# A change to a kernel

A Trainium2 kernel in raw Bass. Each change is traced through the code before it is run; then its result is given, and at the end why.

## The inputs

From the reference program:

~~~python
kernel_name = 'mk_cond_resid_d2_seqx_r4_0ffcd6'
_drawn_inputs = setup_inputs
def setup_inputs(seed: int=0):
    np.random.seed(seed)
    _w = jnp.asarray
    def _rec_inputs():
        import jax
        import jax.numpy as jnp
        _rk = jax.random.key(seed)
        x = -0.000125 + 0.9999 * jax.random.normal(jax.random.fold_in(_rk, 1), (128, 64, 1024), jnp.float32)
        _lenS = 64 - jax.random.randint(jax.random.fold_in(_rk, 7), (128,), 0, max(1, 64 // 4) + 1, jnp.int32)
        _lenS2 = 64 - jax.random.randint(jax.random.fold_in(_rk, 8), (128,), 0, max(1, 64 // 4) + 1, jnp.int32)
        itok_B_3_7 = jax.random.randint(jax.random.fold_in(_rk, 11), (128,), 3, 8, jnp.int32)
        itok_B_0_15 = jax.random.randint(jax.random.fold_in(_rk, 12), (128,), 0, 16, jnp.int32)
        return (x, itok_B_3_7, itok_B_0_15)
    x, itok_B_3_7, itok_B_0_15 = _rec_inputs()
    def _L0_cond_setup():
        import jax, jax.numpy as jnp
        import numpy as np
        RANK = 16
        ALPHA = 16.0
        SCALING = ALPHA / RANK
        N_ADAPTERS = 8
        IN_F = 1024
        OUT_F = 1024
        BATCH = 4
        SEQ = 512
        key = jax.random.key(seed)
        kx, ka, kb, ki = jax.random.split(key, 4)
        x = jax.random.normal(kx, (BATCH, SEQ, IN_F), dtype=jnp.float32)
        A = jax.random.normal(ka, (N_ADAPTERS, OUT_F, RANK), dtype=jnp.float32) * 0.02
        B = jax.random.normal(kb, (N_ADAPTERS, RANK, IN_F), dtype=jnp.float32) * 0.02
        adapter_ids = jax.random.randint(ki, (BATCH,), 0, N_ADAPTERS, dtype=jnp.int32)
        return {'x': x, 'A': A, 'B': B, 'adapter_ids': adapter_ids}
    _L0_cond_all = _L0_cond_setup()
    _L0_cond_in = {k: v for k, v in _L0_cond_all.items() if k in ('A', 'B')}
    del _L0_cond_all
    def _L1_cond_setup():
        import jax, jax.numpy as jnp
        import numpy as np
        NUM_CONDITIONS = 16
        IN_CH = 64
        OUT_CH = 64
        B = 64
        T = 1024
        key = jax.random.key(seed)
        k_x, k_w, k_c = jax.random.split(key, 3)
        x = jax.random.normal(k_x, (B, IN_CH, T), dtype=jnp.float32)
        bound = float(np.sqrt(6.0 / IN_CH))
        weights = jax.random.uniform(k_w, (NUM_CONDITIONS, IN_CH, OUT_CH), dtype=jnp.float32, minval=-bound, maxval=bound)
        condition = jax.random.randint(k_c, (B,), 0, NUM_CONDITIONS, dtype=jnp.int64)
        return {'x': x, 'weights': weights, 'condition': condition}
    _L1_cond_all = _L1_cond_setup()
    _L1_cond_in = {k: v for k, v in _L1_cond_all.items() if k in ('weights',)}
    del _L1_cond_all
    return {'x': x, 'itok_B_3_7': itok_B_3_7, 'itok_B_0_15': itok_B_0_15, 'L0_cond_A': _L0_cond_in['A'], 'L0_cond_B': _L0_cond_in['B'], 'L1_cond_weights': _L1_cond_in['weights']}
def setup_inputs(seed=0):
    import zlib
    import numpy as np
    out = dict(_drawn_inputs(seed))
    spreads = {}
    factors = {}
    for name, (base, spread) in spreads.items():
        noise = np.random.default_rng([zlib.crc32(name.encode()), seed]).standard_normal(out[name].shape)
        drawn = base * np.exp(spread * noise) if base else spread * noise
        out[name] = jnp.asarray(drawn.astype(out[name].dtype))
    for name, factor in factors.items():
        out[name] = (out[name] * factor).astype(out[name].dtype)
    return out
~~~

## The kernel

This version passes the check below.

~~~python
from contextlib import ExitStack
import concourse.bass as bass
from concourse import mybir
ALU = mybir.AluOpType
F32 = mybir.dt.float32
F32R = mybir.dt.float32r
I32 = mybir.dt.int32
P = 128
PAIR = 2
RING = 4
BANK = 512
SLOTS = 4
TILE_COLS = 32
def cond_resid_kernel(nc, x, adapter_id, mix_id, lora_a, lora_b, mix_w, ident, low_rows, slot_part,
                      chunk_rows, out):
    batches, C, T = x.shape
    adapters, _, R = lora_a.shape
    mixes = mix_w.shape[0]
    pairs = batches // PAIR
    K = T // P
    H = T // BANK
    KH = K // H
    AH = adapters // H
    PART = P // PAIR
    assert C == PART and adapters * R == P and PAIR * SLOTS * R == P and PAIR * R == TILE_COLS
    assert pairs % RING == 0 and H == 2
    x_dram = x.rearrange("(n b) c t -> n (b c) t", b=PAIR)
    out_dram = out.rearrange("(n b) c t -> n (b c) t", b=PAIR)
    with ExitStack() as ctx:
        def sb(name, shape, dt=F32):
            return ctx.enter_context(nc.sbuf_tensor(name, shape, dt))
        def psum(name, shape):
            return ctx.enter_context(nc.psum_tensor(name, shape, F32))
        def sem(name):
            return ctx.enter_context(nc.semaphore(name))
        PICK_A, PICK_B, PICK_W = range(3)
        ids_ahead = (0, 2, 2)
        ids_kind = (0, 0, 1)
        ids_top = (adapters, mixes)
        ids_raw = sb("ids_raw", [1, 2, batches], I32)
        unread = sb("unread", [1, 1])
        idle_rows = sb("idle_rows", [P, BANK], mybir.dt.bfloat16)
        ids = sb("ids", [1, 2, batches], I32)
        identity = sb("identity", [P, P])
        low_sb = sb("low_sb", [P, 1])
        slot_sb = sb("slot_sb", [P, 2, P])
        chunk_sb = sb("chunk_sb", [P, K])
        pick_chunk = sb("pick_chunk", [P, K, 2, P], F32R)
        a_turned = sb("a_turned", [P, 2, T], F32R)
        a_rows = sb("a_rows", [P, adapters, K, R])
        b_rows = sb("b_rows", [P, T])
        b_table = sb("b_table", [P, K, adapters, R])
        a_table = sb("a_table", [P, adapters, T], F32R)
        w_full = sb("w_full", [P, mixes, C])
        x_sb = sb("x_sb", [P, RING, T])
        x_hi = sb("x_hi", [P, RING, T], F32R)
        x_lo = sb("x_lo", [P, RING, T], F32R)
        x_t = sb("x_t", [P, 2, K, P])
        b_pair = sb("b_pair", [P, 2, K, PAIR, R])
        w_pair = sb("w_pair", [P, 2, P])
        w_pair_parts = sb("w_pair_parts", [P, 2, 2, P], F32R)
        a_pair = sb("a_pair", [P, 2, T], F32R)
        bx_t = sb("bx_t", [P, P])
        bx_sum = sb("bx_sum", [P, PAIR, R])
        bx = sb("bx", [P, P])
        v_hi = sb("v_hi", [P, P], F32R)
        v_pair = sb("v_pair", [P, 2, P], F32R)
        y_sb = sb("y_sb", [P, RING, T])
        ps_xt = psum("ps_xt", [P, 2, BANK])
        ps_out = psum("ps_out", [P, 2, H, BANK])
        ps_bx = psum("ps_bx", [P, BANK])
        ps_sv = psum("ps_sv", [P, 2, P])
        ps_s, ps_v = ps_sv[:, 0, :], ps_sv[:, 1, :]
        consts_loaded = sem("consts_loaded")
        ids_loaded = sem("ids_loaded")
        identity_loaded = sem("identity_loaded")
        slots_loaded = sem("slots_loaded")
        idle_ready = sem("idle_ready")
        ids_ready = sem("ids_ready")
        a_loaded = sem("a_loaded")
        b_loaded = sem("b_loaded")
        w_loaded = sem("w_loaded")
        zeroed = sem("zeroed")
        bt_turned = sem("bt_turned")
        bt_copied = sem("bt_copied")
        chunks_ready = sem("chunks_ready")
        at_turned = sem("at_turned")
        at_high = sem("at_high")
        at_low = sem("at_low")
        at_spread = sem("at_spread")
        at_copied = [sem("at_copied_act"), sem("at_copied_dve")]
        w_table = sem("w_table")
        x_loaded = [sem(f"x_loaded{s}") for s in range(RING)]
        xt_turned = sem("xt_turned")
        xt_copied = sem("xt_copied")
        bx_summed = sem("bx_summed")
        bxt_copied = sem("bxt_copied")
        bx_turned = sem("bx_turned")
        bx_added = sem("bx_added")
        bx_spread = sem("bx_spread")
        v_made = sem("v_made")
        v_high = sem("v_high")
        v_split = sem("v_split")
        x_high = sem("x_high")
        x_low = sem("x_low")
        b_picked = sem("b_picked")
        w_picked = sem("w_picked")
        w_high = sem("w_high")
        w_split = sem("w_split")
        a_picked = sem("a_picked")
        w_used = sem("w_used")
        out_summed = sem("out_summed")
        y_copied = sem("y_copied")
        y_stored = [sem(f"y_stored{s}") for s in range(RING)]
        block = ctx.enter_context(nc.Block())
        def spread_bank(g):
            return ps_out[:, g // H % 2, g % H, :]
        def a_table_part(g):
            k, h = g // H, g % H
            return a_table[:, h * AH:(h + 1) * AH, :].rearrange("p n (o k) -> p k n o", k=K)[:, k, :, :]
        SPREAD_FIRST = 3 * H * K // 4
        def past(eng, semaphore, count):
            if not isinstance(count, int) or count > 0:
                eng.wait_ge(semaphore, count)
        def turn_steps(eng, step, turn, s):
            ids_of = {}
            def picked(user, t):
                if user not in ids_of:
                    ids_of[user] = turn_ids(eng, user, turn, s)
                return ids_of[user][t]
            for t in range(s, RING):
                step(turn, t, picked)
        def lead_in(eng, step, ahead):
            turn_steps(eng, step, -1, RING - ahead)
        def turns(eng, step, first=1):
            for turn in range(first):
                turn_steps(eng, step, turn, 0)
            with eng.Fori(first, pairs // RING - 1) as turn:
                turn_steps(eng, step, turn, 0)
            turn_steps(eng, step, pairs // RING - 1, 0)
        def exists(turn, s):
            return not isinstance(turn, int) or 0 <= turn * RING + s < pairs
        def turn_ids(eng, user, turn, s):
            first = turn * RING + s + ids_ahead[user]
            steps = range(s, RING)
            if isinstance(turn, int):
                steps = [t for t in steps if exists(turn, t + ids_ahead[user])]
                first = turn * RING + min(steps, default=0) + ids_ahead[user]
            if not steps:
                return {}
            _, values = nc.values_load_multi_w_load_instructions(
                ids[0:1, ids_kind[user], bass.ds(first * PAIR, PAIR * len(steps))], engines=[eng.engine], min_val=0,
                max_val=ids_top[ids_kind[user]] - 1, skip_runtime_bounds_check_because="the ids were clamped to the table")
            return {t: values[PAIR * i:PAIR * (i + 1)] for i, t in enumerate(steps)}
        @block.sync
        def _(sp):
            sp.dma_start(identity[:], ident).then_inc(identity_loaded, 16)
            sp.dma_start(a_rows[:].rearrange("p n k r -> p n (k r)"),
                         lora_a.rearrange("n (p k) r -> p n (k r)", k=K)).then_inc(a_loaded, 16)
            sp.dma_start(b_rows[:], lora_b.rearrange("n r i -> (n r) i")).then_inc(b_loaded, 16)
            for b in range(PAIR):
                sp.dma_start(w_full[b * PART:(b + 1) * PART],
                             mix_w.rearrange("m c d -> c m d")).then_inc(w_loaded, 16)
            def load(turn, s):
                if not exists(turn, s):
                    return
                n = turn * RING + s
                past(sp, xt_turned, H * (n - RING + 1))
                past(sp, x_low, n - RING + 1)
                sp.dma_start(x_sb[:, s % RING, :], x_dram[n]).then_inc(x_loaded[s % RING], 16)
            def store(turn, s):
                if not exists(turn, s):
                    return
                n = turn * RING + s
                past(sp, y_copied, H * (n + 1))
                sp.dma_start(out_dram[n], y_sb[:, s % RING, :]).then_inc(y_stored[s % RING], 16)
            def step(turn, s, _):
                load(turn, s + 3)
                store(turn, s - 1)
            lead_in(sp, step, 3)
            turns(sp, step)
            store(pairs // RING - 1, RING - 1)
            for s in range(RING):
                sp.wait_ge(y_stored[s], 16 * pairs // RING)
        @block.gpsimd
        def _(pool):
            nc.gpsimd.memset(idle_rows[:], 0.0).then_inc(idle_ready, 1)
            nc.gpsimd.memset(w_pair[:], 0.0).then_inc(zeroed, 1)
            def step(turn, s, _):
                n = turn * RING + s + 2
                if exists(turn, s + 2):
                    past(pool, x_high, n + 1)
                    past(pool, w_used, n - RING + 1)
                    q = (s + 2) % RING
                    nc.gpsimd.tensor_tensor(x_lo[:, q, :], x_sb[:, q, :], x_hi[:, q, :].bitcast(F32),
                                            ALU.subtract).then_inc(x_low, 1)
            lead_in(pool, step, 2)
            turns(pool, step)
        @block.scalar
        def _(act):
            for dst, src in ((slot_sb, slot_part), (chunk_sb, chunk_rows)):
                act.dma_start(dst[:], src).then_inc(slots_loaded, 16)
            for kind, source in enumerate((adapter_id, mix_id)):
                act.dma_start(ids_raw[0:1, kind, :], source.rearrange("(a b) -> a b", a=1)).then_inc(ids_loaded, 16)
            act.dma_start(low_sb[:], low_rows).then_inc(consts_loaded, 16)
            act.wait_ge(identity_loaded, 16)
            nc.scalar.copy(unread[:], identity[0:1, 0:1])
            for h in range(H):
                act.wait_ge(at_turned, h + 1)
                nc.scalar.copy(a_turned[:, 0, h * BANK:(h + 1) * BANK], ps_out[:, 0, h, :]).then_inc(at_high, 1)
            for h in range(H):
                act.wait_ge(bt_turned, h + 1)
                nc.scalar.copy(b_table[:, h * KH:(h + 1) * KH].rearrange("p k n r -> p k (n r)"),
                               ps_xt[:, h, :].rearrange("p (k n) -> p k n", k=KH)).then_inc(bt_copied, 1)
            act.wait_ge(ids_ready, 2)
            act.wait_ge(w_table, PAIR)
            act.wait_ge(bt_copied, H)
            act.wait_ge(zeroed, 2)
            def pick_w(turn, s, picked):
                if not exists(turn, s):
                    return
                n = turn * RING + s
                chosen = picked(PICK_W, s - ids_ahead[PICK_W])
                past(act, v_made, n - 1)
                past(act, w_split, n - 1)
                for b in range(PAIR):
                    half = slice(b * PART, (b + 1) * PART)
                    last = nc.scalar.copy(w_pair[half, s % 2, half].rearrange("p (m d) -> p m d", m=1),
                                          w_full[half, bass.ds(chosen[b], 1), :])
                last.then_inc(w_picked, 1)
            def pick_b(turn, s, picked):
                if not exists(turn, s):
                    return
                n = turn * RING + s
                chosen = picked(PICK_B, s - ids_ahead[PICK_B])
                past(act, bx_summed, n - 1)
                for b in range(PAIR):
                    last = nc.scalar.copy(b_pair[:, s % 2, :, b, :].rearrange("p k (n r) -> p k n r", n=1),
                                          b_table[:, :, bass.ds(chosen[b], 1), :])
                last.then_inc(b_picked, 1)
            def copy_xt(turn, s, h):
                if not exists(turn, s):
                    return
                n = turn * RING + s
                past(act, xt_turned, H * n + h + 1)
                past(act, bx_summed, n - 1)
                nc.scalar.copy(x_t[:, s % 2, h * KH:(h + 1) * KH, :],
                               ps_xt[:, h, :].rearrange("p (k c) -> p k c", k=KH)).then_inc(xt_copied, 1)
            def copy_y(turn, s, h):
                if not exists(turn, s):
                    return
                n = turn * RING + s
                past(act, out_summed, H * n + h + 1)
                past(act, y_stored[s % RING], 16 * (turn + s // RING))
                nc.scalar.copy(y_sb[:, s % RING, h * BANK:(h + 1) * BANK],
                               ps_out[:, s % 2, h, :]).then_inc(y_copied, 1)
            def spread_bx(turn, s):
                if not exists(turn, s):
                    return
                n = turn * RING + s
                past(act, bx_added, n + 1)
                past(act, v_made, n)
                nc.scalar.copy(bx[:].rearrange("p (b q r) -> p b q r", b=PAIR, q=SLOTS),
                               bx_sum[:].rearrange("p b (q r) -> p b q r", q=1)
                               .to_broadcast([P, PAIR, SLOTS, R])).then_inc(bx_spread, 1)
            def high_v(turn, s):
                if not exists(turn, s):
                    return
                n = turn * RING + s
                past(act, v_made, n + 1)
                past(act, v_split, n)
                nc.scalar.copy(v_hi[:], ps_v).then_inc(v_high, 1)
            def step(turn, s, picked):
                copy_xt(turn, s + 1, 0)
                copy_y(turn, s - 1, 0)
                spread_bx(turn, s)
                copy_y(turn, s - 1, 1)
                copy_xt(turn, s + 1, 1)
                pick_b(turn, s + 2, picked)
                high_v(turn, s)
                pick_w(turn, s + 2, picked)
            def copy_a_table(steps):
                for g in steps:
                    act.wait_ge(at_spread, g + 1)
                    nc.scalar.copy(a_table_part(g), spread_bank(g)).then_inc(at_copied[0], 1)
            copy_a_table(range(0, SPREAD_FIRST, 2))
            lead_in(act, step, 2)
            copy_a_table(range(SPREAD_FIRST, H * K, 2))
            turns(act, step, first=2)
            for h in range(H):
                copy_y(pairs // RING - 1, RING - 1, h)
        @block.vector
        def _(dve):
            dve.wait_ge(slots_loaded, 2 * 16)
            for k in range(K):
                nc.vector.tensor_scalar(pick_chunk[:, k, :, :], slot_sb[:], chunk_sb[:, k:k + 1], None,
                                        ALU.mult).then_inc(chunks_ready, 1)
            for h in range(H):
                dve.wait_ge(at_high, h + 1)
                nc.vector.tensor_tensor(a_turned[:, 1, h * BANK:(h + 1) * BANK], ps_out[:, 0, h, :],
                                        a_turned[:, 0, h * BANK:(h + 1) * BANK].bitcast(F32),
                                        ALU.subtract).then_inc(at_low, 1)
            nc.vector.memset(ps_v, 0.0).then_inc(zeroed, 1)
            dve.wait_ge(ids_loaded, 2 * 16)
            for kind in range(2):
                nc.vector.tensor_scalar(ids[0:1, kind, :], ids_raw[0:1, kind, :], 0, ids_top[kind] - 1,
                                        ALU.max, ALU.min).then_inc(ids_ready, 1)
            def high_x(turn, s):
                if not exists(turn, s):
                    return
                n = turn * RING + s
                past(dve, x_loaded[s % RING], 16 * (turn + s // RING + 1))
                past(dve, w_used, n - RING + 1)
                nc.vector.tensor_copy(x_hi[:, s % RING, :], x_sb[:, s % RING, :]).then_inc(x_high, 1)
            def split_w(turn, s):
                if not exists(turn, s):
                    return
                n = turn * RING + s
                past(dve, w_picked, n + 1)
                past(dve, w_used, n - 1)
                hi, lo = w_pair_parts[:, s % 2, 0, :], w_pair_parts[:, s % 2, 1, :]
                nc.vector.tensor_copy(hi, w_pair[:, s % 2, :]).then_inc(w_high, 1)
                past(dve, w_high, n + 1)
                nc.vector.tensor_tensor(lo, w_pair[:, s % 2, :], hi.bitcast(F32), ALU.subtract).then_inc(w_split, 1)
            def pick_a(turn, s, picked):
                if not exists(turn, s):
                    return
                n = turn * RING + s
                chosen = picked(PICK_A, s - ids_ahead[PICK_A])
                past(dve, out_summed, H * (n - 1))
                for b in range(PAIR):
                    half = slice(b * PART, (b + 1) * PART)
                    last = nc.vector.tensor_copy(
                        a_pair[half, s % 2, :].rearrange("p (n t) -> p n t", n=1),
                        a_table[half, bass.ds(chosen[b], 1), :])
                last.then_inc(a_picked, 1)
            def split_v(turn, s):
                if not exists(turn, s):
                    return
                n = turn * RING + s
                past(dve, v_high, n + 1)
                past(dve, out_summed, H * (n - 1))
                nc.vector.scalar_tensor_tensor(out=v_pair[:, s % 2, :], in0=v_hi[:].bitcast(F32),
                                               scalar=low_sb[:, 0:1], in1=ps_v,
                                               op0=ALU.mult, op1=ALU.add).then_inc(v_split, 1)
            def copy_bxt(turn, s):
                if not exists(turn, s):
                    return
                n = turn * RING + s
                past(dve, bx_summed, n + 1)
                past(dve, bx_turned, n)
                nc.vector.tensor_copy(bx_t[:], ps_bx[:, 0:P]).then_inc(bxt_copied, 1)
            def add_tiles(turn, s):
                if not exists(turn, s):
                    return
                n = turn * RING + s
                past(dve, bx_turned, n + 1)
                past(dve, bx_spread, n)
                nc.vector.tensor_reduce(bx_sum[:].rearrange("p b r -> p (b r)"),
                                        ps_s.rearrange("p (g c) -> p c g", c=TILE_COLS),
                                        mybir.AxisListType.X, ALU.add).then_inc(bx_added, 1)
            def step(turn, s, picked):
                split_v(turn, s - 1)
                copy_bxt(turn, s)
                high_x(turn, s + 2)
                add_tiles(turn, s)
                pick_a(turn, s, picked)
                split_w(turn, s + 1)
            dve.wait_ge(w_loaded, PAIR * 16)
            for b in range(PAIR):
                half = slice(b * PART, (b + 1) * PART)
                eye = identity[half, half].rearrange("p (m c) -> p m c", m=1).to_broadcast([PART, mixes, C])
                nc.vector.tensor_tensor(w_full[half], w_full[half], eye, ALU.add).then_inc(w_table, 1)
            for s in range(2):
                high_x(0, s)
            dve.wait_ge(ids_ready, 2)
            for g in range(1, H * K, 2):
                dve.wait_ge(at_spread, g + 1)
                nc.vector.tensor_copy(a_table_part(g), spread_bank(g)).then_inc(at_copied[1], 1)
            dve.wait_ge(consts_loaded, 16)
            split_w(0, 0)
            for half in at_copied:
                dve.wait_ge(half, H * K // 2)
            turns(dve, step)
            split_v(pairs // RING - 1, RING - 1)
        @block.tensor
        def _(pe):
            def keep_clock(times):
                for _ in range(times):
                    nc.tensor.matmul(ps_bx[:], idle_rows[:, 0:P], idle_rows[:], start=True, stop=True)
            pe.wait_ge(idle_ready, 1)
            keep_clock(9)
            pe.wait_ge(identity_loaded, 16)
            pe.wait_ge(a_loaded, 16)
            for h in range(H):
                for n in range(AH):
                    last = nc.tensor.transpose(ps_out[:, 0, h, n * P:(n + 1) * P],
                                               a_rows[:, h * AH + n, :, :].rearrange("p k r -> p (k r)"),
                                               identity[:])
                last.then_inc(at_turned, 1)
            pe.wait_ge(b_loaded, 16)
            for h in range(H):
                for k in range(KH):
                    last = nc.tensor.transpose(ps_xt[:, h, k * P:(k + 1) * P],
                                               b_rows[:, (h * KH + k) * P:(h * KH + k + 1) * P], identity[:])
                last.then_inc(bt_turned, 1)
            pe.wait_ge(bt_copied, H)
            def turn_x(turn, s, h):
                if not exists(turn, s):
                    return
                n = turn * RING + s
                if h == 0:
                    past(pe, x_loaded[s % RING], 16 * (turn + s // RING + 1))
                past(pe, xt_copied, H * (n - 1) + h + 1)
                for k in range(KH):
                    at = (h * KH + k) * P
                    last = nc.tensor.transpose(ps_xt[:, h, k * P:(k + 1) * P],
                                               x_sb[:, s % RING, at:at + P], identity[:])
                last.then_inc(xt_turned, 1)
            def sum_bx(turn, s, h):
                if not exists(turn, s):
                    return
                n = turn * RING + s
                if h == 0:
                    past(pe, b_picked, n + 1)
                    past(pe, bxt_copied, n)
                past(pe, xt_copied, H * n + h + 1)
                for k in range(h * KH, (h + 1) * KH):
                    g = k % 4
                    last = nc.tensor.matmul(ps_bx[g * TILE_COLS:(g + 1) * TILE_COLS, 0:P],
                                            b_pair[:, s % 2, k, :, :].rearrange("p b r -> p (b r)"),
                                            x_t[:, s % 2, k, :], start=(h == 0), stop=(h == H - 1),
                                            tile_position=(0, g * TILE_COLS))
                if h == H - 1:
                    last.then_inc(bx_summed, 1)
            def turn_bx(turn, s):
                if not exists(turn, s):
                    return
                n = turn * RING + s
                past(pe, bxt_copied, n + 1)
                past(pe, bx_added, n)
                past(pe, v_split, n)
                nc.tensor.transpose(ps_s, bx_t[:], identity[:]).then_inc(bx_turned, 1)
            def make_v(turn, s):
                if not exists(turn, s):
                    return
                n = turn * RING + s
                past(pe, bx_spread, n + 1)
                past(pe, w_picked, n + 1)
                for b in range(PAIR):
                    half = slice(b * PART, (b + 1) * PART)
                    last = nc.tensor.matmul(ps_v[half, half], bx[:, half], w_pair[:, s % 2, half],
                                            start=True, stop=True, tile_position=(0, b * PART))
                last.then_inc(v_made, 1)
            def mix(turn, s, h):
                if not exists(turn, s):
                    return
                n = turn * RING + s
                if h == 0:
                    past(pe, w_split, n + 1)
                    past(pe, x_low, n + 1)
                past(pe, y_copied, H * (n - 2) + h + 1)
                cols = slice(h * BANK, (h + 1) * BANK)
                q = s % RING
                hi, lo = w_pair_parts[:, s % 2, 0, :], w_pair_parts[:, s % 2, 1, :]
                nc.tensor.matmul(ps_out[:, s % 2, h, :], hi, x_hi[:, q, cols], start=True, stop=False)
                nc.tensor.matmul(ps_out[:, s % 2, h, :], hi, x_lo[:, q, cols], start=False, stop=False)
                last = nc.tensor.matmul(ps_out[:, s % 2, h, :], lo, x_hi[:, q, cols], start=False, stop=False)
                if h == H - 1:
                    last.then_inc(w_used, 1)
            def add_adapter(turn, s, h):
                if not exists(turn, s):
                    return
                n = turn * RING + s
                if h == 0:
                    past(pe, v_split, n + 1)
                    past(pe, a_picked, n + 1)
                nc.tensor.matmul(ps_out[:, s % 2, h, :], v_pair[:, s % 2, :],
                                 a_pair[:, s % 2, h * BANK:(h + 1) * BANK],
                                 start=False, stop=True).then_inc(out_summed, 1)
            def step(turn, s, _):
                turn_x(turn, s + 1, 0)
                for h in range(H):
                    add_adapter(turn, s - 1, h)
                turn_bx(turn, s)
                mix(turn, s, 0)
                turn_x(turn, s + 1, 1)
                mix(turn, s, 1)
                make_v(turn, s)
                sum_bx(turn, s + 1, 0)
                sum_bx(turn, s + 1, 1)
            def spread_a(steps):
                for g in steps:
                    k, h = g // H, g % H
                    past(pe, at_copied[g % 2], g // 2 - 1)
                    for part in range(2):
                        last = nc.tensor.matmul(spread_bank(g), pick_chunk[:, k, part, :],
                                                a_turned[:, part, h * BANK:(h + 1) * BANK],
                                                start=(part == 0), stop=(part == 1))
                    last.then_inc(at_spread, 1)
            keep_clock(12)
            pe.wait_ge(chunks_ready, K)
            pe.wait_ge(at_low, H)
            spread_a(range(SPREAD_FIRST))
            for h in range(H):
                turn_x(0, 0, h)
            spread_a(range(SPREAD_FIRST, H * K))
            for h in range(H):
                sum_bx(0, 0, h)
            for half in at_copied:
                pe.wait_ge(half, H * K // 2)
            turns(pe, step)
            for h in range(H):
                add_adapter(pairs // RING - 1, RING - 1, h)
_INS = ["x", "itok_B_3_7", "itok_B_0_15", "L0_cond_A", "L0_cond_B", "L1_cond_weights"]
def kernel(**inputs):
    import numpy as _np
    import concourse.bacc as _bacc
    from concourse import mybir as _mybir
    from concourse.bass_utils import run_bass_kernel_spmd as _run
    named = {name: _np.ascontiguousarray(inputs[name]) for name in _INS}
    rank = named["L0_cond_A"].shape[2]
    row = _np.arange(P)
    slot = row // rank % SLOTS
    named["ident"] = _np.eye(P, dtype=_np.float32)
    named["low_rows"] = -(slot // 2)[:, None].astype(_np.float32)
    same_rank = row[:, None] % rank == row[None, :] % rank
    named["slot_part"] = _np.stack([same_rank & (slot[None, :] % 2 == part) for part in range(2)], 1).astype(_np.float32)
    named["chunk_rows"] = _np.repeat(_np.eye(P // rank, dtype=_np.float32), rank, axis=0)
    nc = _bacc.Bacc("TRN2", target_bir_lowering=False, num_devices=1)
    arrays, args = {}, []
    for name, a in named.items():
        arrays[f"in_{name}_dram"] = a
        args.append(nc.dram_tensor(f"in_{name}_dram", a.shape, _mybir.dt.from_np(a.dtype), kind="ExternalInput").ap())
    shape = named["x"].shape
    args.append(nc.dram_tensor("out_0_dram", shape, _mybir.dt.float32, kind="ExternalOutput").ap())
    cond_resid_kernel(nc, *args)
    r = _run(nc, [arrays], core_ids=[0])
    return r.results[0]["out_0_dram"]
~~~

## The check

Each version is built for the chip and then run in the instruction-level simulator with its race detector on. The run must end, and the outputs must be finite and agree with the reference within bounds. A version can fail by a data race, a semaphore race, a deadlock, NaN or inf, wrong values, a read of memory that it has not written, or a refusal by the build. The simulator fills memory that was never written with NaN and refuses most reads of bytes that still belong to an earlier tile.

## Change 1, to the kernel above

~~~diff
--- before.py
+++ after.py
@@ -11,8 +11,7 @@
 BANK = 512
 SLOTS = 4
 TILE_COLS = 32
-def cond_resid_kernel(nc, x, adapter_id, mix_id, lora_a, lora_b, mix_w, ident, low_rows, slot_part,
-                      chunk_rows, out):
+def cond_resid_kernel(nc, x, adapter_id, mix_id, lora_a, lora_b, mix_w, ident, masks, out):
     batches, C, T = x.shape
     adapters, _, R = lora_a.shape
     mixes = mix_w.shape[0]
@@ -21,6 +20,8 @@
     H = T // BANK
     KH = K // H
     AH = adapters // H
+    KR = KH * R
+    STEPS = H * K
     PART = P // PAIR
     assert C == PART and adapters * R == P and PAIR * SLOTS * R == P and PAIR * R == TILE_COLS
     assert pairs % RING == 0 and H == 2
@@ -42,12 +43,14 @@
         idle_rows = sb("idle_rows", [P, BANK], mybir.dt.bfloat16)
         ids = sb("ids", [1, 2, batches], I32)
         identity = sb("identity", [P, P])
-        low_sb = sb("low_sb", [P, 1])
-        slot_sb = sb("slot_sb", [P, 2, P])
-        chunk_sb = sb("chunk_sb", [P, K])
-        pick_chunk = sb("pick_chunk", [P, K, 2, P], F32R)
-        a_turned = sb("a_turned", [P, 2, T], F32R)
-        a_rows = sb("a_rows", [P, adapters, K, R])
+        masks_sb = sb("masks_sb", [P, P + KH + 1])
+        slot_mask = masks_sb[:, 0:P]
+        chunk_mask = masks_sb[:, P:P + KH]
+        low_rows = masks_sb[:, P + KH:P + KH + 1]
+        pick_chunk = sb("pick_chunk", [P, KH, P], F32R)
+        a_rows = sb("a_rows", [P, adapters, H, KR])
+        a_parts = sb("a_parts", [P, H, adapters, 2, KR], F32R)
+        a_turned = sb("a_turned", [P, H, adapters, P], F32R)
         b_rows = sb("b_rows", [P, T])
         b_table = sb("b_table", [P, K, adapters, R])
         a_table = sb("a_table", [P, adapters, T], F32R)
@@ -71,10 +74,9 @@
         ps_bx = psum("ps_bx", [P, BANK])
         ps_sv = psum("ps_sv", [P, 2, P])
         ps_s, ps_v = ps_sv[:, 0, :], ps_sv[:, 1, :]
-        consts_loaded = sem("consts_loaded")
         ids_loaded = sem("ids_loaded")
         identity_loaded = sem("identity_loaded")
-        slots_loaded = sem("slots_loaded")
+        masks_loaded = sem("masks_loaded")
         idle_ready = sem("idle_ready")
         ids_ready = sem("ids_ready")
         a_loaded = sem("a_loaded")
@@ -84,9 +86,10 @@
         bt_turned = sem("bt_turned")
         bt_copied = sem("bt_copied")
         chunks_ready = sem("chunks_ready")
+        a_high = sem("a_high")
+        a_low = sem("a_low")
         at_turned = sem("at_turned")
-        at_high = sem("at_high")
-        at_low = sem("at_low")
+        at_taken = [sem("at_taken_act"), sem("at_taken_dve")]
         at_spread = sem("at_spread")
         at_copied = [sem("at_copied_act"), sem("at_copied_dve")]
         w_table = sem("w_table")
@@ -118,7 +121,13 @@
         def a_table_part(g):
             k, h = g // H, g % H
             return a_table[:, h * AH:(h + 1) * AH, :].rearrange("p n (o k) -> p k n o", k=K)[:, k, :, :]
-        SPREAD_FIRST = 3 * H * K // 4
+        SPREAD_FIRST = 3 * STEPS // 4
+        HIGH_X_AFTER = (STEPS // 2 - 1, STEPS - 5)
+        def take_a_turned(eng, copy, h):
+            for half in range(H):
+                eng.wait_ge(at_turned, H * half + h + 1)
+                copy(a_turned[:, half, h * AH:(h + 1) * AH, :].rearrange("p n q -> p (n q)"),
+                     ps_out[:, half, h, :]).then_inc(at_taken[h], 1)
         def past(eng, semaphore, count):
             if not isinstance(count, int) or count > 0:
                 eng.wait_ge(semaphore, count)
@@ -155,7 +164,7 @@
         @block.sync
         def _(sp):
             sp.dma_start(identity[:], ident).then_inc(identity_loaded, 16)
-            sp.dma_start(a_rows[:].rearrange("p n k r -> p n (k r)"),
+            sp.dma_start(a_rows[:].rearrange("p n h k -> p n (h k)"),
                          lora_a.rearrange("n (p k) r -> p n (k r)", k=K)).then_inc(a_loaded, 16)
             sp.dma_start(b_rows[:], lora_b.rearrange("n r i -> (n r) i")).then_inc(b_loaded, 16)
             for b in range(PAIR):
@@ -186,6 +195,16 @@
         def _(pool):
             nc.gpsimd.memset(idle_rows[:], 0.0).then_inc(idle_ready, 1)
             nc.gpsimd.memset(w_pair[:], 0.0).then_inc(zeroed, 1)
+            pool.wait_ge(ids_loaded, 2 * 16)
+            for kind in range(2):
+                nc.gpsimd.tensor_scalar(ids[0:1, kind, :], ids_raw[0:1, kind, :], 0, ids_top[kind] - 1,
+                                        ALU.max, ALU.min).then_inc(ids_ready, 1)
+            pool.wait_ge(identity_loaded, 16)
+            pool.wait_ge(w_loaded, PAIR * 16)
+            for b in range(PAIR):
+                half = slice(b * PART, (b + 1) * PART)
+                eye = identity[half, half].rearrange("p (m c) -> p m c", m=1).to_broadcast([PART, mixes, C])
+                nc.gpsimd.tensor_tensor(w_full[half], w_full[half], eye, ALU.add).then_inc(w_table, 1)
             def step(turn, s, _):
                 n = turn * RING + s + 2
                 if exists(turn, s + 2):
@@ -198,24 +217,19 @@
             turns(pool, step)
         @block.scalar
         def _(act):
-            for dst, src in ((slot_sb, slot_part), (chunk_sb, chunk_rows)):
-                act.dma_start(dst[:], src).then_inc(slots_loaded, 16)
+            act.dma_start(masks_sb[:], masks).then_inc(masks_loaded, 16)
             for kind, source in enumerate((adapter_id, mix_id)):
                 act.dma_start(ids_raw[0:1, kind, :], source.rearrange("(a b) -> a b", a=1)).then_inc(ids_loaded, 16)
-            act.dma_start(low_sb[:], low_rows).then_inc(consts_loaded, 16)
-            act.wait_ge(identity_loaded, 16)
-            nc.scalar.copy(unread[:], identity[0:1, 0:1])
-            for h in range(H):
-                act.wait_ge(at_turned, h + 1)
-                nc.scalar.copy(a_turned[:, 0, h * BANK:(h + 1) * BANK], ps_out[:, 0, h, :]).then_inc(at_high, 1)
+            act.wait_ge(idle_ready, 1)
+            nc.scalar.copy(unread[:], idle_rows[0:1, 0:1])
+            act.wait_ge(a_loaded, 16)
+            for half in range(H):
+                nc.scalar.copy(a_parts[:, half, :, 0, :], a_rows[:, :, half, :]).then_inc(a_high, 1)
+            take_a_turned(act, nc.scalar.copy, 0)
             for h in range(H):
                 act.wait_ge(bt_turned, h + 1)
                 nc.scalar.copy(b_table[:, h * KH:(h + 1) * KH].rearrange("p k n r -> p k (n r)"),
                                ps_xt[:, h, :].rearrange("p (k n) -> p k n", k=KH)).then_inc(bt_copied, 1)
-            act.wait_ge(ids_ready, 2)
-            act.wait_ge(w_table, PAIR)
-            act.wait_ge(bt_copied, H)
-            act.wait_ge(zeroed, 2)
             def pick_w(turn, s, picked):
                 if not exists(turn, s):
                     return
@@ -284,27 +298,27 @@
                     act.wait_ge(at_spread, g + 1)
                     nc.scalar.copy(a_table_part(g), spread_bank(g)).then_inc(at_copied[0], 1)
             copy_a_table(range(0, SPREAD_FIRST, 2))
+            act.wait_ge(ids_ready, 2)
+            act.wait_ge(bt_copied, H)
+            act.wait_ge(w_table, PAIR)
+            act.wait_ge(zeroed, 2)
             lead_in(act, step, 2)
-            copy_a_table(range(SPREAD_FIRST, H * K, 2))
+            copy_a_table(range(SPREAD_FIRST, STEPS, 2))
             turns(act, step, first=2)
             for h in range(H):
                 copy_y(pairs // RING - 1, RING - 1, h)
         @block.vector
         def _(dve):
-            dve.wait_ge(slots_loaded, 2 * 16)
-            for k in range(K):
-                nc.vector.tensor_scalar(pick_chunk[:, k, :, :], slot_sb[:], chunk_sb[:, k:k + 1], None,
+            dve.wait_ge(masks_loaded, 16)
+            for k in range(KH):
+                nc.vector.tensor_scalar(pick_chunk[:, k, :], slot_mask, chunk_mask[:, k:k + 1], None,
                                         ALU.mult).then_inc(chunks_ready, 1)
-            for h in range(H):
-                dve.wait_ge(at_high, h + 1)
-                nc.vector.tensor_tensor(a_turned[:, 1, h * BANK:(h + 1) * BANK], ps_out[:, 0, h, :],
-                                        a_turned[:, 0, h * BANK:(h + 1) * BANK].bitcast(F32),
-                                        ALU.subtract).then_inc(at_low, 1)
             nc.vector.memset(ps_v, 0.0).then_inc(zeroed, 1)
-            dve.wait_ge(ids_loaded, 2 * 16)
-            for kind in range(2):
-                nc.vector.tensor_scalar(ids[0:1, kind, :], ids_raw[0:1, kind, :], 0, ids_top[kind] - 1,
-                                        ALU.max, ALU.min).then_inc(ids_ready, 1)
+            for half in range(H):
+                dve.wait_ge(a_high, half + 1)
+                nc.vector.tensor_tensor(a_parts[:, half, :, 1, :], a_rows[:, :, half, :],
+                                        a_parts[:, half, :, 0, :].bitcast(F32), ALU.subtract).then_inc(a_low, 1)
+            take_a_turned(dve, nc.vector.tensor_copy, 1)
             def high_x(turn, s):
                 if not exists(turn, s):
                     return
@@ -341,7 +355,7 @@
                 past(dve, v_high, n + 1)
                 past(dve, out_summed, H * (n - 1))
                 nc.vector.scalar_tensor_tensor(out=v_pair[:, s % 2, :], in0=v_hi[:].bitcast(F32),
-                                               scalar=low_sb[:, 0:1], in1=ps_v,
+                                               scalar=low_rows, in1=ps_v,
                                                op0=ALU.mult, op1=ALU.add).then_inc(v_split, 1)
             def copy_bxt(turn, s):
                 if not exists(turn, s):
@@ -366,21 +380,15 @@
                 add_tiles(turn, s)
                 pick_a(turn, s, picked)
                 split_w(turn, s + 1)
-            dve.wait_ge(w_loaded, PAIR * 16)
-            for b in range(PAIR):
-                half = slice(b * PART, (b + 1) * PART)
-                eye = identity[half, half].rearrange("p (m c) -> p m c", m=1).to_broadcast([PART, mixes, C])
-                nc.vector.tensor_tensor(w_full[half], w_full[half], eye, ALU.add).then_inc(w_table, 1)
-            for s in range(2):
-                high_x(0, s)
-            dve.wait_ge(ids_ready, 2)
-            for g in range(1, H * K, 2):
+            for g in range(1, STEPS, 2):
                 dve.wait_ge(at_spread, g + 1)
                 nc.vector.tensor_copy(a_table_part(g), spread_bank(g)).then_inc(at_copied[1], 1)
-            dve.wait_ge(consts_loaded, 16)
+                if g in HIGH_X_AFTER:
+                    high_x(0, HIGH_X_AFTER.index(g))
+            dve.wait_ge(ids_ready, 2)
             split_w(0, 0)
             for half in at_copied:
-                dve.wait_ge(half, H * K // 2)
+                dve.wait_ge(half, STEPS // 2)
             turns(dve, step)
             split_v(pairs // RING - 1, RING - 1)
         @block.tensor
@@ -389,22 +397,22 @@
                 for _ in range(times):
                     nc.tensor.matmul(ps_bx[:], idle_rows[:, 0:P], idle_rows[:], start=True, stop=True)
             pe.wait_ge(idle_ready, 1)
-            keep_clock(9)
+            keep_clock(12)
             pe.wait_ge(identity_loaded, 16)
-            pe.wait_ge(a_loaded, 16)
-            for h in range(H):
-                for n in range(AH):
-                    last = nc.tensor.transpose(ps_out[:, 0, h, n * P:(n + 1) * P],
-                                               a_rows[:, h * AH + n, :, :].rearrange("p k r -> p (k r)"),
-                                               identity[:])
-                last.then_inc(at_turned, 1)
+            for half in range(H):
+                pe.wait_ge(a_low, half + 1)
+                for h in range(H):
+                    for n in range(AH):
+                        last = nc.tensor.transpose(
+                            ps_out[:, half, h, n * P:(n + 1) * P],
+                            a_parts[:, half, h * AH + n, :, :].rearrange("p q k -> p (q k)").bitcast(F32), identity[:])
+                    last.then_inc(at_turned, 1)
             pe.wait_ge(b_loaded, 16)
             for h in range(H):
                 for k in range(KH):
                     last = nc.tensor.transpose(ps_xt[:, h, k * P:(k + 1) * P],
                                                b_rows[:, (h * KH + k) * P:(h * KH + k + 1) * P], identity[:])
                 last.then_inc(bt_turned, 1)
-            pe.wait_ge(bt_copied, H)
             def turn_x(turn, s, h):
                 if not exists(turn, s):
                     return
@@ -492,23 +500,21 @@
             def spread_a(steps):
                 for g in steps:
                     k, h = g // H, g % H
+                    pe.wait_ge(at_taken[h], H if g % (2 * H) >= H else k // KH + 1)
                     past(pe, at_copied[g % 2], g // 2 - 1)
-                    for part in range(2):
-                        last = nc.tensor.matmul(spread_bank(g), pick_chunk[:, k, part, :],
-                                                a_turned[:, part, h * BANK:(h + 1) * BANK],
-                                                start=(part == 0), stop=(part == 1))
-                    last.then_inc(at_spread, 1)
-            keep_clock(12)
-            pe.wait_ge(chunks_ready, K)
-            pe.wait_ge(at_low, H)
+                    nc.tensor.matmul(spread_bank(g), pick_chunk[:, k % KH, :],
+                                     a_turned[:, k // KH, h * AH:(h + 1) * AH, :].rearrange("p n q -> p (n q)"),
+                                     start=True, stop=True).then_inc(at_spread, 1)
+            pe.wait_ge(chunks_ready, KH)
             spread_a(range(SPREAD_FIRST))
+            pe.wait_ge(bt_copied, H)
             for h in range(H):
                 turn_x(0, 0, h)
-            spread_a(range(SPREAD_FIRST, H * K))
+            spread_a(range(SPREAD_FIRST, STEPS))
             for h in range(H):
                 sum_bx(0, 0, h)
             for half in at_copied:
-                pe.wait_ge(half, H * K // 2)
+                pe.wait_ge(half, STEPS // 2)
             turns(pe, step)
             for h in range(H):
                 add_adapter(pairs // RING - 1, RING - 1, h)
@@ -523,10 +529,12 @@
     row = _np.arange(P)
     slot = row // rank % SLOTS
     named["ident"] = _np.eye(P, dtype=_np.float32)
-    named["low_rows"] = -(slot // 2)[:, None].astype(_np.float32)
-    same_rank = row[:, None] % rank == row[None, :] % rank
-    named["slot_part"] = _np.stack([same_rank & (slot[None, :] % 2 == part) for part in range(2)], 1).astype(_np.float32)
-    named["chunk_rows"] = _np.repeat(_np.eye(P // rank, dtype=_np.float32), rank, axis=0)
+    chunks = P // (2 * rank)
+    part_rows, chunk_rows = row // (P // 2), row // rank % chunks
+    named["masks"] = _np.concatenate([
+        (row[:, None] % rank == row[None, :] % rank) & (slot[None, :] % 2 == part_rows[:, None]),
+        chunk_rows[:, None] == _np.arange(chunks)[None, :],
+        -(slot // 2)[:, None]], 1).astype(_np.float32)
     nc = _bacc.Bacc("TRN2", target_bir_lowering=False, num_devices=1)
     arrays, args = {}, []
     for name, a in named.items():
~~~

### Trace

1. Hunks in order (K=8, H=2, KH=4, AH=4, R=16, KR=64, STEPS=16).
- Signature: three constants become `masks`.
- `KR`, `STEPS` added.
- SBUF: `masks_sb` [128,133]; `pick_chunk` [P,4,P]; `a_rows` [P,8,2,64]; `a_parts` [P,2,8,2,64] F32R; `a_turned` [P,2,8,128] F32R.
- Semaphores: `masks_loaded`, `a_high`, `a_low`, `at_taken[0..1]` new; four removed.
- `SPREAD_FIRST`=12, `HIGH_X_AFTER`=(7,11), `take_a_turned` reads `ps_out[:, half, h]`.
- SP: `a_rows` view renamed.
- Pool: takes the id clamp and the `w_full += eye`.
- ACT: masks DMA, hi copy into `a_parts`, take h=0; four waits move after the first `copy_a_table`.
- DVE: 4 `pick_chunk` ops, lo subtract, take h=1, `high_x` inside the copy loop, `low_rows` view.
- PE: transposes read `a_parts` into all four `ps_out` banks; one matmul per spread step; `bt_copied` wait moves.
- Host: `masks` built.

2. Values. `a_rows[p,n,half,kk*16+r]` = A[n, 8p+4·half+kk, r]. Transposing `a_parts[:, half, n]` viewed `(q k)` gives partition j = q·64+kk·16+r, column p, with q=0 hi and q=1 lo. The mask is slot_mask[j,c] = (j%16==c%16) and (slot[c]%2 == j//64); chunk_mask[j,k'] = (j//16%4==k'). So `pick_chunk[:, k%KH]` column c has one nonzero row: q=slot[c]%2, kk=k%4, r=c%16. With half=k//4 the output is part slot%2 of A[n, 8p+k, r], and `a_table_part(g)` puts it at t=8p+k. The old two-matmul sum selected the same element. The concatenation bool, bool, int casts to float32; `-(slot//2)` fills column 132, which `low_rows` views. Values agree.

3. F32R rounding. ACT writes hi as F32R, DVE writes lo = a − hi as F32R. The transposes read them bitcast to F32 into fp32 PSUM, and the take copies write F32R values that are already rounded, so hi+lo keeps its accuracy. Each transpose fills a 128-column piece with nothing accumulated; the Trainium skill, "PSUM — Partial Sum Buffer", states four transposes packed in one bank are fine for that reason.

4. `a_parts` order. `act.wait_ge(a_loaded, 16)` precedes the hi copies. DVE's `a_high >= half+1` covers the hi read and, through ACT's wait, the `a_rows` read. `pe.wait_ge(a_low, half + 1)` covers both parts. Both q slices are written before PE reads, so no NaN enters.

5. `at_turned` counts: (half0,h0)=1, (0,1)=2, (1,0)=3, (1,1)=4. The take waits `H*half+h+1`: ACT 1 then 3, DVE 2 then 4. These match. Could DVE's `memset(ps_v)` or a take share a bank with PE? `ps_sv` is its own tensor, and each take reads a finished bank while PE writes a different (half,h) bank. ACT reads h=0 banks, DVE h=1 banks.

6. Does a spread matmul overwrite a bank not yet taken? `spread_bank(g)` = `ps_out[:, g//2%2, g%2]`; the wait is `H if g%4>=2 else k//KH+1`.
- g=0: bank (0,0), reads `a_turned` half 0, needs at_taken[0]≥1; waits 1.
- g=1: bank (0,1), waits at_taken[1]≥1.
- g=2, 3: banks (1,h), wait 2, the second take.
- g=8: k=4, half 1, waits 2. g=15: waits 2.
Bank reuse at g from g−4 uses `at_copied[g%2] >= g//2-1`: g=4 waits 1 (copy g=0), g=15 waits 6 (copy g=11). `chunks_ready` reaches 4 = KH. Each take precedes that engine's table copies in its queue, so no cycle arises there.

7. `ps_xt` after the moved wait. `pe.wait_ge(bt_copied, H)` now stands just before `turn_x(0,0,h)`, the next writer of `ps_xt`. ACT issues those copies after its takes, needing only `bt_turned`, which PE raises before any spread. The write-after-read stays ordered.

8. Deadlock in the lead-in, walked by hand.
- PE: g=0..11 needs ACT copies up to g=6 and DVE copies up to g=7; `turn_x(0,0)` needs only `x_loaded[0]` (xt_copied counts −1 and 0 are skipped).
- DVE: after g=7 runs `high_x(0,0)` (x_loaded[0]≥16), after g=11 `high_x(0,1)` (x_loaded[1]≥16). SP's lead-in loads n=0,1,2 with all `past` counts ≤0.
- ACT: copies g=0..10, four waits, lead-in t=2: pick_b(0), pick_w(0); t=3: copy_xt(0) waits xt_turned 1, 2; pick_b(1), pick_w(1) have count 0. Then g=12, 14.
- PE g=12..15 need ACT 5, 6 (g=8, 10) and DVE 5, 6 (g=9, 11). The DVE increment for g=11 comes before `high_x(0,1)`.
- `sum_bx(0)` needs b_picked 1 and xt_copied 2, both from the lead-in.
- Pool: clamp and add wait only on DMAs; then x_lo n=0, 1 wait on x_high 1, 2, which DVE supplies. `x_high` still counts n+1.
No cycle.

9. Waits removed from DVE. `slots_loaded` and `consts_loaded` become `masks_loaded >= 16` at its top, one DMA on one semaphore, covering `low_rows`. `ids_ready >= 2` stays before `turns`. DVE no longer touches `w_full` or `identity`. ACT's dropped `identity_loaded` wait: ACT now reads `idle_rows` after `idle_ready`, and Pool waits on `identity_loaded` itself. ACT's `pick_w` follows `w_table`, `zeroed >= 2` (Pool memset plus DVE memset) and `ids_ready`. `make_v` follows the `ps_v` memset through `w_picked`.

10. Pool operands. All are SBUF, as GpSimd has no PSUM port. The Trainium skill, "GPSIMD Engine Reference", warns that consecutive Pool instructions are not a barrier between cores. The neighbours here touch distinct bytes: `ids` kinds 0 and 1, `w_full` halves 0:64 and 64:128, then `x_lo`; none reads what the previous one wrote. For b=1 both inputs start at partition 64, as `identity[half, half]` and `w_full[half]` show. The clamp runs max/min on int32 ids 0..15 on one partition, exact in fp32; whether the build takes an int32 `tensor_scalar` with max/min on GpSimd, the Trainium skill does not say. `ids_ready` and `w_table` have a single incrementing engine, waited at their full count of 2.

11. Semaphores. `at_taken[h]`, `a_high`, `a_low` each have one producer engine. `ids_loaded` is waited at the full 32. Repeated PE waits at a value already met, such as 1 at g=4 after 2 at g=2, cannot be met wrongly, since the count only grows.

12. Space. Added `a_parts` 8192 B; `pick_chunk` falls from 8192 B to 2048 B; the masks fall from 1060 B to 532 B; `a_turned` stays 8192 B. Net growth is about 1.5 KiB. The total is roughly 4+8+8+2+4+4+32+4 for tables, 64 for four x/y rings, 16 for `x_t` and `a_pair`, under 10 more: about 156 KiB of 208.

13. Weighing. No fault followed from steps 2–12. The riskiest new access is the g=2, 3 spread write into `ps_out[:, 1, h]`, freshly holding transposed A, closed by `pe.wait_ge(at_taken[h], H if g % (2 * H) >= H else ...)`. The residual risk is a build refusal of the Pool int32 clamp or of the bitcast transposes. The version should pass.

Verdict before the run: it passes the check (chance of passing: 77 in 100).

### Result

The version failed with a data race.

~~~text
RaceCondition: Serialization hazard (Pool instruction with Q7 core 4 writing SBUF partitions 64-79 then Pool instruction with Q7 core 0 writing SBUF partitions 64-79): the earlier instruction is Pool instruction #6 and engine Pool is only synchronized with Pool instructions through #4 when the current instruction issues; two Q7 cores both reading, or both writing, the same 16 SBUF partitions at the same time can corrupt data and hang the Pool engine (seen on trn2 hardware). Make the Pool engine wait for the earlier instruction's completion before it issues the current one.
Earlier instruction:
I-179 :  PL Memset out=[dt.float32@w_pair_set:[[256, 128], [1, 256]]] mode=Const constant=0  update:S[zeroed]++1
Current instruction:
I-186 :  PL TensorTensor out=[dt.float32@w_full_set+65536:[[1024, 64], [1, 1024]]] in=[dt.float32@w_full_set+65536:[[1024, 64], [1, 1024]], dt.float32@identity_set+8256:[[128, 64], [0, 16], [1, 64]]] op=AluOpType.add  update:S[w_table]++1
~~~

## Trying a fix

The message names I-179, Pool's `memset(w_pair[:], 0.0)`, as instruction #6, and I-186, the `w_full` add for b=1: offsets 65536 = 64*1024 and 8256 = 64*128+64. Pool is synchronized only through #4. Cores count from an operand's start partition, so the memset gives partitions 64-79 to core 4 and the add gives them to core 0. The change moved `nc.gpsimd.tensor_tensor(w_full[half], ...)` to Pool; its DMA waits do not cover the memset, and step 10 looked only at bytes. The `idle_rows` memset has the same overlap. Afterwards `x_lo`, with core 4 on 64-79, can overlap the b=1 add, because `x_high` does not follow `w_table`. Pool has to wait for both memsets before the adds and for both adds before `x_lo`; this keeps the adds on Pool. `zeroed` mixes two producers, so only 2 proves Pool's share.

~~~diff
--- before.py
+++ after.py
@@ -202,8 +202,11 @@
             pool.wait_ge(identity_loaded, 16)
             pool.wait_ge(w_loaded, PAIR * 16)
+            pool.wait_ge(idle_ready, 1)
+            pool.wait_ge(zeroed, 2)
             for b in range(PAIR):
                 half = slice(b * PART, (b + 1) * PART)
                 eye = identity[half, half].rearrange("p (m c) -> p m c", m=1).to_broadcast([PART, mixes, C])
                 nc.gpsimd.tensor_tensor(w_full[half], w_full[half], eye, ALU.add).then_inc(w_table, 1)
+            pool.wait_ge(w_table, PAIR)
             def step(turn, s, _):
                 n = turn * RING + s + 2
~~~

Both memsets finish before the b=1 add issues, and both adds finish before the first `x_lo`. The two adds use the same cores on disjoint partitions, and the clamps use core 0 on partition 0. The second `zeroed` increment comes from DVE's `ps_v` memset, which needs only `masks_loaded`, so no cycle arises. No tile or count changes. The remaining risk is a fault later in the run that this message hid. Chance of passing: 88 in 100.

The patched version passed the check.

The run confirms that the added waits remove the reported hazard; the patched version was not run on a chip. Both adds stay on Pool. They give up overlap with the two memsets, and `x_lo` no longer overlaps the adds. `pool.wait_ge(zeroed, 2)` also holds the adds until DVE's `ps_v` memset. The `idle_ready` and `w_table` waits were not tested alone, so their need is not proven.

## Why change 1 failed

The deciding rule comes from the message: two Q7 cores must not both read, or both write, the same 16 partitions unordered, even in different tensors. The memset also stands in the passing kernel. There the add ran on DVE and every Pool instruction covered all 128 partitions, so each core kept its own.

The message reports corruption and hangs on trn2; this version was not run on a chip.

The trace in hindsight. Step 10 went wrong. It cited the warning about Q7 cores, then set it aside with "The neighbours here touch distinct bytes" and "none reads what the previous one wrote". It weighed only shared bytes and read-after-write, and not which core takes which partitions in each instruction. Its list of neighbours left out both memsets. It noted "For b=1 both inputs start at partition 64" but used that only to compare the two inputs.

The printed code showed that the b=1 add is the only Pool instruction not starting at partition 0. Step 8 had even written "clamp and add wait only on DMAs", which shows that the order was missing, but used it only against deadlock. Step 13 therefore named the wrong riskiest access.

Step 12's "under 10 more" is low: the small tensors sum to about 11.6 KiB, for a total near 158 KiB, still far below 208. The counts of steps 5, 6 and 8 recount correctly.

To carry over. When work moves to Pool, list the partitions that every Pool compute instruction reads and those that it writes, memsets included. Where two instructions both read, or both write, overlapping partitions, even in different tensors, and those operands start at different partitions, check that a wait on Pool orders the later instruction after the earlier one's completion.
